# A change to a kernel

A Trainium2 kernel in raw Bass. Each change is traced through the code before it is run; then its result is given, and at the end why.

## The inputs

From the reference program:

~~~python
kernel_name = 'mk_conv_preact_d1_conv_nchw256_e9570a'
_drawn_inputs = setup_inputs
def setup_inputs(seed: int = 0):
    np.random.seed(seed)
    _w = jnp.asarray
    def _rec_inputs():
        import jax
        import jax.numpy as jnp
        _gk = jax.random.key(seed)
        x = -7.109e-05 + 0.9999 * jax.random.normal(jax.random.fold_in(_gk, 1), (16, 256, 128, 128), jnp.float32)
        return x
    x = _rec_inputs()
    def _L0_conv_setup():
        import jax, jax.numpy as jnp
        import numpy as np
        POS_IDX = np.array([0, 2, 4, 10, 14, 20, 22, 24])
        NEG_IDX = np.array([6, 7, 8, 11, 13, 16, 17, 18])
        def _build_rpdc_kernel(weight):
            C = weight.shape[0]
            w = weight.reshape(C, 1, 9)
            tap = w[:, :, 1:]
            buf = jnp.zeros((C, 1, 25), dtype=weight.dtype)
            buf = buf.at[:, :, POS_IDX].set(tap)
            buf = buf.at[:, :, NEG_IDX].set(-tap)
            return buf.reshape(C, 1, 5, 5)
        key = jax.random.key(seed)
        kx, kw = jax.random.split(key)
        x = jax.random.normal(kx, (16, 256, 128, 128), dtype=jnp.float32)
        weight = jax.random.normal(kw, (256, 1, 3, 3), dtype=jnp.float32) * 0.1
        return {'x': x, 'weight': weight}
    _L0_conv_all = _L0_conv_setup()
    _L0_conv_in = {k: v for k, v in _L0_conv_all.items() if k in ('weight', )}
    del _L0_conv_all
    return {
        "x": x,
        "L0_conv_weight": _L0_conv_in["weight"],
    }
def setup_inputs(seed=0):
    import zlib
    import numpy as np
    out = dict(_drawn_inputs(seed))
    spreads = {}
    factors = {}
    for name, (base, spread) in spreads.items():
        noise = np.random.default_rng([zlib.crc32(name.encode()), seed]).standard_normal(out[name].shape)
        drawn = base * np.exp(spread * noise) if base else spread * noise
        out[name] = jnp.asarray(drawn.astype(out[name].dtype))
    for name, factor in factors.items():
        out[name] = (out[name] * factor).astype(out[name].dtype)
    return out
~~~

## The kernel

This version passes the check below. Lines that stand in the diff are not repeated here, as marked.

~~~python
from contextlib import ExitStack
import numpy as np
# ... lines 3 to 46 stand in the diff
        def sb(name, shape, dt=F32):
# ... lines 48 to 460 stand in the diff
        m[:, wi, max(0, wi - 2 * HALO):min(OUTW, wi + 1)] = 1.0
    return m.reshape(P, -1)
def kernel(x, L0_conv_weight):
    import numpy as _np
    import concourse.bacc as _bacc
    from concourse import mybir as _mybir
    from concourse.bass_utils import run_bass_kernel_spmd as _run
    nc = _bacc.Bacc("TRN2", target_bir_lowering=False, num_devices=1)
    arrays = {
        "x_dram": _np.ascontiguousarray(x),
        "taps_dram": _np.ascontiguousarray(_np.asarray(L0_conv_weight).reshape(-1, TAPS + 1)[:, 1:].T),
        "tap_select_dram": tap_selection(),
        "band_mask_dram": band_positions(),
    }
    args = [nc.dram_tensor(n, a.shape, _mybir.dt.from_np(a.dtype), kind="ExternalInput").ap()
            for n, a in arrays.items()]
    out = nc.dram_tensor("out_dram", arrays["x_dram"].shape, _mybir.dt.float32, kind="ExternalOutput").ap()
    preact_conv(nc, *args, out)
    r = _run(nc, [arrays], core_ids=[0])
    return r.results[0]["out_dram"]
~~~

## The check

Each version is built for the chip and then run in the instruction-level simulator with its race detector on. The run must end, and the outputs must be finite and agree with the reference within bounds. A version can fail by a data race, a semaphore race, a deadlock, NaN or inf, wrong values, a read of memory that it has not written, or a refusal by the build. The simulator fills memory that was never written with NaN and refuses most reads of bytes that still belong to an earlier tile.

## Change 1, to the kernel above

~~~diff
--- before.py
+++ after.py
@@ -3,44 +3,41 @@
 import concourse.bass as bass
 from concourse import mybir
 F32 = mybir.dt.float32
-F32R = mybir.dt.float32r
 ALU = mybir.AluOpType
 ACT = mybir.ActivationFunctionType
 P = 128
 BLK = 32
 QR = P // BLK
+HP = P // 2
 HALO = 2
 OUTW = BLK - 2 * HALO
 TAPS = 8
 PERIOD = 5
-DH = 5
-DIAGS = DH + QR - 1
+DIAGS = 5 + QR - 1
+NJ = DIAGS * PERIOD
 CG = 8
 QB = 4
 SLOTS = 4
 PAIRS = CG // 2
 RING = 4
-AHEAD = 3
-BANKS = 2
 EPS = 1e-5
 POS = [0, 2, 4, 10, 14, 20, 22, 24]
 NEG = [6, 7, 8, 11, 13, 16, 17, 18]
-SCALE_STEPS = ["inverse", "square", "ratio", "scale"]
-def after(t, step):
-    return t * len(SCALE_STEPS) + (SCALE_STEPS.index(step) + 1)
+QUADRANTS = (0, 2, 1, 3)
+EVENT = 2
 def preact_conv(nc, x, taps, tap_select, band_mask, out):
     B, C, H, W = x.shape
     G = C // CG
     assert H == P and B // QB == SLOTS
     NBLK = -(-W // OUTW)
     WP = NBLK * OUTW
-    GAP = WP - W
     ROWS = QB * NBLK
     IS = BLK + 2
     HALF = ROWS // 2 * BLK
     REPS = -(-OUTW // PERIOD)
-    NJ = DH * PERIOD
     N_ALL = CG * H * W
+    IMG = CG * WP
+    ULEN = QB * IMG + 2 * HALO
     x_q = x.rearrange("(k b) (g c) (i q) w -> g k b q i c w", b=QB, c=CG, q=QR)
     out_q = out.rearrange("(k b) (g c) (i q) w -> g k b q i c w", b=QB, c=CG, q=QR)
     with ExitStack() as ctx:
@@ -48,413 +45,368 @@
             return ctx.enter_context(nc.sbuf_tensor(name, shape, dt))
         def sem(name):
             return ctx.enter_context(nc.semaphore(name))
-        SLOT = CG * QB * WP + 2 * HALO
-        xt = sb("xt", [P, SLOTS, SLOT])
-        patches = sb("patches", [P, 2, 2 * ROWS, IS])
-        hi = sb("hi", [P, RING, 2 * ROWS, IS], F32R)
-        lo = sb("lo", [P, RING, 2 * ROWS, IS], F32R)
+        xt = sb("xt", [P, SLOTS, QB, CG, WP])
+        u = sb("u", [P, 2, ULEN])
+        patches = sb("patches", [P, RING, 2 * ROWS, IS])
         z = sb("z", [P, 2, QB, CG // 2 * NBLK, BLK])
-        bands = sb("bands", [P, CG, 2, 3 * QR, BLK], F32R)
+        bands = sb("bands", [P, CG, 3 * QR, BLK])
         periods = sb("periods", [P, C, NJ])
-        per_hi = sb("per_hi", [P, CG, DIAGS * PERIOD], F32R)
-        per_lo = sb("per_lo", [P, CG, DIAGS * PERIOD], F32R)
         mask = sb("mask", [P, REPS * PERIOD])
         ones = sb("ones", [P, P])
         eps = sb("eps", [P, 1])
+        spare = sb("spare", [P, 1])
         sums = sb("sums", [P, 2, 2, QB])
-        mean = sb("mean", [P, SLOTS, QB])
-        var = sb("var", [P, QB])
+        minus_mean = sb("minus_mean", [P, SLOTS, QB])
         root = sb("root", [P, QB])
         inverse = sb("inverse", [P, QB])
-        square = sb("square", [P, QB])
-        ratio = sb("ratio", [P, QB])
-        spare = sb("spare", [P, 1])
-        scale = sb("scale", [P, SLOTS, QB])
-        scratch = xt[0:TAPS, SLOTS - 2:SLOTS].rearrange("p k n -> p (k n)")
+        scale = sb("scale", [P, QB])
+        shift = sb("shift", [P, QB])
+        scratch = xt[0:TAPS, SLOTS - 2:SLOTS].rearrange("p k b c w -> p (k b c w)")
         select_t = scratch[:, 0:NJ * P].rearrange("t (j k) -> t j k", j=NJ)
         taps_t = scratch[:, NJ * P:NJ * P + C]
-        conv = ctx.enter_context(nc.psum_tensor("conv", [P, BANKS, 2, 512], F32))
+        conv = ctx.enter_context(nc.psum_tensor("conv", [P, 2, 2, 512], F32))
         totals = ctx.enter_context(nc.psum_tensor("totals", [P, 512 // QB, QB], F32))
+        stat = ctx.enter_context(nc.psum_tensor("stat", [P, 512 // QB, QB], F32))
         unused = ctx.enter_context(nc.psum_tensor("unused", [P, CG, W], F32))
-        loaded = [sem(f"loaded{k}") for k in range(SLOTS)]
-        stored = sem("stored")
+        var, mean_p, half_p, ratio_p = (stat[:, j, :] for j in range(4))
+        loaded = [[sem(f"loaded{k}_{b}") for b in range(QB)] for k in range(SLOTS)]
+        stored = [sem(f"stored{b}") for b in range(QB)]
         consts_in = sem("consts_in")
         ones_set = sem("ones_set")
         zeros_set = sem("zeros_set")
+        bands_zeroed = sem("bands_zeroed")
         period_made = sem("period_made")
         period_kept = sem("period_kept")
-        per_hi_made = sem("per_hi_made")
-        per_lo_made = sem("per_lo_made")
-        band_hi_made = sem("band_hi_made")
-        band_lo_made = sem("band_lo_made")
+        band_made = sem("band_made")
         sum_made = sem("sum_made")
-        d2_made = sem("d2_made")
+        square_made = sem("square_made")
         totals_made = sem("totals_made")
         mean_made = sem("mean_made")
         root_made = sem("root_made")
-        scale_step = sem("scale_step")
-        border_set = sem("border_set")
+        inverse_made = sem("inverse_made")
+        half_made = sem("half_made")
+        ratio_made = sem("ratio_made")
+        scale_made = sem("scale_made")
+        shift_made = sem("shift_made")
+        u_made = sem("u_made")
         patches_made = sem("patches_made")
-        ends_set = sem("ends_set")
-        hi_made = sem("hi_made")
-        lo_made = sem("lo_made")
+        halo_begun = sem("halo_begun")
         conv_made = sem("conv_made")
-        bank_free = sem("bank_free")
+        z_made = sem("z_made")
         added = sem("added")
-        def x_cols(k, first, n):
-            at = xt[:, k, HALO + first:HALO + first + 1]
-            return bass.AP(tensor=at.tensor, offset=at.offset, ap=[at.ap[0], [CG * WP, QB], [WP, CG], [1, n]])
-        def slot_image(k, b):
-            return x_cols(k, 0, W)[:, b]
-        def bands_of(c, part):
-            return bands[:, c, part, QR - HALO:QR - HALO + DIAGS, 0:REPS * PERIOD].rearrange("p e (a r) -> p e a r", r=PERIOD)
-        def repeated(v):
-            return v.rearrange("p (e r) -> p e r", r=PERIOD).unsqueeze(2).broadcast_to([P, DIAGS, REPS, PERIOD])
-        def mask_of():
-            return mask[:, :].rearrange("p (a r) -> p a r", r=PERIOD).unsqueeze(1)\
-                .broadcast_to([P, DIAGS, REPS, PERIOD])
-        periods_g = periods[:, :, :].rearrange("p (g c) j -> p g c j", c=CG)
+        def image(k, b):
+            return xt[:, k, b, :, 0:W]
+        def u_image(buf, b):
+            at = u[:, buf, b * IMG + HALO:(b + 1) * IMG + HALO]
+            return at.rearrange("p (c w) -> p c w", w=WP)[:, :, 0:W]
         block = ctx.enter_context(nc.Block())
         @block.sync
         def _(sp):
-            def load(g, k):
-                for b in range(QB):
-                    for q in range(QR):
-                        sp.dma_start(slot_image(k, b)[q * BLK:(q + 1) * BLK], x_q[g, k, b, q])\
-                            .then_inc(loaded[k], 16)
-            def store(g, k):
+            def load(g, k, b):
+                for q in QUADRANTS:
+                    sp.dma_start(image(k, b)[q * BLK:(q + 1) * BLK], x_q[g, k, b, q])\
+                        .then_inc(loaded[k][b], 16)
+            def store(g, k, b):
                 t = g * SLOTS + k
-                for b in range(QB):
-                    sp.wait_ge(added, (t * 2 + 1) * QB + b + 1)
-                    for q in range(QR):
-                        sp.dma_start(out_q[g, k, b, q], slot_image(k, b)[q * BLK:(q + 1) * BLK])\
-                            .then_inc(stored, 16)
-                sp.wait_ge(stored, (t * 16 + 16) * QB * QR)
+                sp.wait_ge(added, (t * 2 + 1) * QB + b + 1)
+                for q in QUADRANTS:
+                    sp.dma_start(out_q[g, k, b, q], image(k, b)[q * BLK:(q + 1) * BLK])\
+                        .then_inc(stored[b], 16)
+            def reload(g, k, b):
+                sp.wait_ge(stored[b], (g * SLOTS + k + 1) * 16 * QR)
+                load(g + 1, k, b)
             sp.dma_start(select_t, tap_select).then_inc(consts_in, 16)
             sp.dma_start(taps_t, taps).then_inc(consts_in, 16)
             sp.dma_start(mask[:, :], band_mask).then_inc(consts_in, 16)
             for k in range(SLOTS):
                 if k == SLOTS - 2:
                     sp.wait_ge(period_made, NJ)
-                load(0, k)
+                for b in range(QB):
+                    load(0, k, b)
             with sp.Fori(0, G - 1) as g:
                 for k in range(SLOTS):
-                    store(g, k)
-                    load(g + 1, k)
+                    store(g, k, 0)
+                    store(g, k, 1)
+                    reload(g, k, 0)
+                    store(g, k, 2)
+                    reload(g, k, 1)
+                    store(g, k, 3)
+                    reload(g, k, 2)
+                    reload(g, k, 3)
             for k in range(SLOTS):
-                store(G - 1, k)
+                for b in range(QB):
+                    store(G - 1, k, b)
+            for b in range(QB):
+                sp.wait_ge(stored[b], G * SLOTS * 16 * QR)
         @block.tensor
         def _(pe):
-            pe.wait_ge(consts_in, 48)
-            for j in range(NJ):
-                if j >= 2 * BANKS:
-                    pe.wait_ge(period_kept, j - 2 * BANKS + 1)
-                nc.tensor.matmul(conv[:, j // 2 % BANKS, j % 2, 0:C], select_t[:, j, :], taps_t,
-                                 start=True, stop=True).then_inc(period_made, 1)
-            pe.wait_ge(ones_set, 2)
-            def total(k, what):
-                nc.tensor.matmul(totals[:, what, :], ones[:, :], sums[:, k % 2, what, :], start=True, stop=True)\
+            def pair_of(k, c):
+                return patches[:, (k * PAIRS + c // 2) % RING].rearrange("p (b n) i -> p b n i", b=QB)
+            def above(k, c, half, start, stop):
+                return nc.tensor.matmul(
+                    conv[:, c % 2, half, 0:HALF], bands[HP:P, c, 2 * QR:3 * QR, :],
+                    pair_of(k, c)[HP:P, half * 2:half * 2 + 2, c % 2 * NBLK:(c % 2 + 1) * NBLK, 0:BLK],
+                    start=start, stop=stop)
+            def below(k, c, half, start, stop):
+                return nc.tensor.matmul(
+                    conv[:, c % 2, half, 0:HALF], bands[0:HP, c, 0:QR, :],
+                    pair_of(k, c)[0:HP, half * 2:half * 2 + 2, c % 2 * NBLK:(c % 2 + 1) * NBLK, 2:2 + BLK],
+                    start=start, stop=stop)
+            def centre(k, c, half):
+                return nc.tensor.matmul(
+                    conv[:, c % 2, half, 0:HALF], bands[:, c, QR:2 * QR, :],
+                    pair_of(k, c)[:, half * 2:half * 2 + 2, c % 2 * NBLK:(c % 2 + 1) * NBLK, 1:1 + BLK],
+                    start=False, stop=False)
+            def begin(t, k, c, g, fresh):
+                if k == 0:
+                    pe.wait_ge(band_made, g * CG + c + 1)
+                if c % 2 == 0:
+                    pe.wait_ge(patches_made, t * PAIRS + c // 2 + 1)
+                if not fresh:
+                    pe.wait_ge(z_made, t * CG + c - 1)
+                below(k, c, 0, True, False).then_inc(halo_begun, 1)
+                above(k, c, 1, True, False).then_inc(halo_begun, 1)
+            def finish(n, k, c):
+                pe.wait_ge(halo_begun, n * 2 + 2)
+                below(k, c, 1, False, True)
+                above(k, c, 0, False, True).then_inc(conv_made, 1)
+            def total(e, what):
+                nc.tensor.matmul(totals[:, what, :], ones[:, :], sums[:, e % 2, what, :], start=True, stop=True)\
                     .then_inc(totals_made, 1)
             def quads(g, first, last):
                 for k in range(SLOTS):
                     t = g * SLOTS + k
                     for c in range(CG):
-                        if k == 0:
-                            pe.wait_ge(band_hi_made, g * CG + c + 1)
-                            pe.wait_ge(band_lo_made, g * CG + c + 1)
-                        if c % 2 == 0:
-                            pe.wait_ge(lo_made, t * PAIRS + c // 2 + 1)
-                        pe.wait_ge(bank_free, t * CG + c + 1)
-                        n = 0
-                        for shift in (1, 0, -1):
-                            e = QR * (1 - shift)
-                            for part, moving in ((0, hi), (0, lo), (1, hi)):
-                                pair = moving[:, (k * PAIRS + c // 2) % RING].rearrange(
-                                    "p (b n) i -> p b n i", b=QB)
-                                for half in range(2):
-                                    mm = nc.tensor.matmul(
-                                        conv[:, c % BANKS, half, 0:HALF],
-                                        bands[:, c, part, e:e + QR, :],
-                                        pair[:, half * (QB // 2):(half + 1) * (QB // 2),
-                                             c % 2 * NBLK:(c % 2 + 1) * NBLK, 1 + shift:1 + shift + BLK],
-                                        start=(n == 0), stop=(n == 8))
-                                n += 1
-                        mm.then_inc(conv_made, 1)
-                        if c == 0:
-                            pe.wait_ge(d2_made, t * QB + QB)
-                            if last and k + 1 >= SLOTS:
+                        if not (first and k == 0 and c == 0):
+                            finish(t * CG + c - 1, (k if c else k - 1) % SLOTS, (c - 1) % CG)
+                        begin(t, k, c, g, first and k == 0 and c < 2)
+                        for half in range(2):
+                            centre(k, c, half)
+                        if c == EVENT and not (last and k == SLOTS - 1):
+                            pe.wait_ge(square_made, (t + 2) * QB)
+                            if last and k == SLOTS - 2:
                                 total(k, slice(0, 1))
                             else:
-                                pe.wait_ge(sum_made, (t + 1) * QB + QB)
+                                pe.wait_ge(sum_made, (t + 3) * QB)
                                 total(k, slice(0, 2))
+            pe.wait_ge(consts_in, 48)
+            for j in range(NJ):
+                if j >= 4 and j % 2 == 0:
+                    pe.wait_ge(period_kept, j // 2 - 1)
+                nc.tensor.matmul(conv[:, j // 2 % 2, 0, j % 2 * C:(j % 2 + 1) * C], select_t[:, j, :], taps_t,
+                                 start=True, stop=True).then_inc(period_made, 1)
+            pe.wait_ge(ones_set, 2)
             pe.wait_ge(sum_made, QB)
-            total(-1, slice(1, 2))
+            total(0, slice(1, 2))
+            pe.wait_ge(square_made, QB)
+            pe.wait_ge(sum_made, 2 * QB)
+            total(1, slice(0, 2))
+            pe.wait_ge(period_kept, NJ // 2)
             quads(0, True, False)
             with pe.Fori(1, G - 1) as g:
                 quads(g, False, False)
             quads(G - 1, False, True)
+            finish(G * SLOTS * CG - 1, SLOTS - 1, CG - 1)
         @block.scalar
         def _(act):
-            def sum_x(t, g, k, images):
-                act.wait_ge(loaded[k % SLOTS], (g * 16 + 16) * QB * QR)
-                for b in images:
-                    if b > 0:
-                        act.wait_ge(sum_made, t * QB + b)
-                    elif not isinstance(t, int) or t > 0:
-                        act.wait_ge(d2_made, t * QB)
-                    nc.scalar.activation(unused[:, :, :], slot_image(k % SLOTS, b), ACT.Identity,
-                                         accum_out=sums[:, (k - 1) % 2, 1, b:b + 1]).then_inc(sum_made, 1)
+            def sum_x(t, g, k, b):
+                act.wait_ge(loaded[k % SLOTS][b], (g * 16 + 16) * QR)
+                if not isinstance(t, int) or t >= 2:
+                    act.wait_ge(totals_made, t - 1)
+                if b > 0:
+                    act.wait_ge(sum_made, t * QB + b)
+                elif not isinstance(t, int) or t > 0:
+                    act.wait_ge(square_made, t * QB)
+                nc.scalar.activation(unused[:, :, :], image(k % SLOTS, b), ACT.Identity,
+                                     accum_out=sums[:, k % 2, 1, b:b + 1]).then_inc(sum_made, 1)
             def make_mean(t, k):
                 act.wait_ge(totals_made, t + 1)
-                nc.scalar.activation(mean[:, k % SLOTS, :], totals[:, 1, :], ACT.Identity, scale=1.0 / N_ALL)\
+                nc.scalar.activation(minus_mean[:, k % SLOTS, :], totals[:, 1, :], ACT.Identity, scale=-1.0 / N_ALL)\
                     .then_inc(mean_made, 1)
-            def set_border(t, k):
-                act.wait_ge(mean_made, t + 1)
-                m = mean[:, k % SLOTS, :].unsqueeze(2).unsqueeze(3)
-                nc.scalar.activation(x_cols(k % SLOTS, W, GAP), m.broadcast_to([P, QB, CG, GAP]), ACT.Identity)\
-                    .then_inc(border_set, 1)
-                act.wait_ge(border_set, t * 2 + 1)
-                nc.scalar.activation(x_cols(k % SLOTS, -HALO, HALO)[:, :, 0:1], m.broadcast_to([P, QB, 1, HALO]),
-                                     ACT.Identity).then_inc(border_set, 1)
-            def squares(t, k, images):
-                act.wait_ge(mean_made, t + 1)
-                for b in images:
-                    if b > 0:
-                        act.wait_ge(d2_made, t * QB + b)
-                    nc.scalar.activation(unused[:, :, :], slot_image(k % SLOTS, b), ACT.Square,
-                                         bias=mean[:, k % SLOTS, b:b + 1], scale=-1.0,
-                                         accum_out=sums[:, k % 2, 0, b:b + 1]).then_inc(d2_made, 1)
-            def take_root(t, first):
+            def squares(t, k, b):
+                if b > 0:
+                    act.wait_ge(square_made, t * QB + b)
+                else:
+                    act.wait_ge(mean_made, t + 1)
+                    act.wait_ge(sum_made, t * QB + QB)
+                nc.scalar.activation(unused[:, :, :], image(k % SLOTS, b), ACT.Square,
+                                     bias=minus_mean[:, k % SLOTS, b:b + 1],
+                                     accum_out=sums[:, (k - 1) % 2, 0, b:b + 1]).then_inc(square_made, 1)
+            def take_root(t, k):
                 act.wait_ge(totals_made, t + 2)
-                if not first:
-                    act.wait_ge(scale_step, after(t - 1, "scale"))
-                nc.scalar.activation(var[:, :], totals[:, 0, :], ACT.Identity, bias=eps[:, :], scale=1.0 / N_ALL)\
+                if not isinstance(t, int) or t >= 1:
+                    act.wait_ge(shift_made, t)
+                nc.scalar.activation(var, totals[:, 0, :], ACT.Identity, bias=eps[:, :], scale=1.0 / N_ALL)\
                     .then_inc(root_made, 1)
+                nc.scalar.activation(mean_p, minus_mean[:, k % SLOTS, :], ACT.Identity).then_inc(root_made, 1)
                 nc.scalar.activation(root[:, :], totals[:, 0, :], ACT.Sqrt, bias=eps[:, :], scale=1.0 / N_ALL)\
                     .then_inc(root_made, 1)
-            def ends(n, buffer, k, quad):
-                if not isinstance(n, int) or n >= 2:
-                    act.wait_ge(lo_made, n - 1)
-                act.wait_ge(mean_made, quad + 1)
-                m = mean[:, k % SLOTS, :].unsqueeze(2).unsqueeze(3).broadcast_to([P, QB, 2 * NBLK, 2])
-                v = patches[:, buffer].rearrange("p (b n) i -> p b n i", b=QB)
-                nc.scalar.activation(v[:, :, :, 0:IS:IS - 1], m, ACT.Identity).then_inc(ends_set, 1)
-            def split_hi(n, slot, quad):
-                if slot % PAIRS < 2:
-                    ends(n, slot % PAIRS, slot // PAIRS, quad)
-                    act.wait_ge(ends_set, quad * 2 + slot % PAIRS + 1)
-                act.wait_ge(patches_made, n + 1)
-                if not isinstance(n, int) or n >= RING:
-                    act.wait_ge(bank_free, (n - RING) * 2 + 2 + BANKS)
-                nc.scalar.activation(hi[:, slot % RING], patches[:, slot % 2], ACT.Identity).then_inc(hi_made, 1)
-            def round_periods(g):
-                if not isinstance(g, int) or g >= 1:
-                    act.wait_ge(band_hi_made, g * CG)
-                    act.wait_ge(per_lo_made, g * QR)
-                for q in range(QR):
-                    part = slice(q * BLK, (q + 1) * BLK)
-                    nc.scalar.activation(per_hi[part, :, q * PERIOD:q * PERIOD + NJ], periods_g[part, g],
-                                         ACT.Identity).then_inc(per_hi_made, 1)
-            def quads(g, first, last):
+            def normalize(t, k, b):
+                act.wait_ge(shift_made, t + 1)
+                if not isinstance(t, int) or t >= 2:
+                    act.wait_ge(patches_made, (t - 1) * PAIRS)
+                nc.scalar.activation(u_image(k % 2, b), image(k % SLOTS, b), ACT.Identity,
+                                     scale=scale[:, b:b + 1], bias=shift[:, b:b + 1]).then_inc(u_made, 1)
+            def after_event(t, g, k, left):
+                if left >= 1:
+                    take_root(t + 1, k + 1)
+                if left >= 2:
+                    make_mean(t + 2, k + 2)
+                    squares(t + 2, k + 2, 0)
+                    squares(t + 2, k + 2, 1)
+                if left >= 1:
+                    for b in range(QB):
+                        normalize(t + 1, k + 1, b)
+                if left >= 2:
+                    squares(t + 2, k + 2, 2)
+                    squares(t + 2, k + 2, 3)
+                if left >= 3:
+                    for b in range(QB):
+                        sum_x(t + 3, g + (k + 3) // SLOTS, k + 3, b)
+            def quads(g, last):
                 nc.scalar.activation(spare[:, :], ones[:, 0:1], ACT.Sqrt)
                 for k in range(SLOTS):
-                    t = g * SLOTS + k
-                    ahead = not (last and k + 1 >= SLOTS)
-                    for p in range(PAIRS):
-                        if not (last and k * PAIRS + p + AHEAD >= SLOTS * PAIRS):
-                            split_hi(t * PAIRS + p + AHEAD, k * PAIRS + p + AHEAD, t + (p + AHEAD) // PAIRS)
-                        half = range(p % 2 * (QB // 2), (p % 2 + 1) * (QB // 2))
-                        if p == 0:
-                            take_root(t, first and k == 0)
-                        if p == 0 and ahead:
-                            make_mean(t + 1, k + 1)
-                            set_border(t + 1, k + 1)
-                        if p < 2 and ahead:
-                            squares(t + 1, k + 1, half)
-                        if p >= 2 and not (last and k + 2 >= SLOTS):
-                            sum_x(t + 2, g + (k + 2) // SLOTS, k + 2, half)
-                    if k == SLOTS - 2 and not last:
-                        round_periods(g + 1)
-            sum_x(0, 0, 0, range(QB))
-            act.wait_ge(zeros_set, SLOTS + 3)
-            act.wait_ge(period_kept, NJ)
-            round_periods(0)
+                    after_event(g * SLOTS + k, g, k, SLOTS - 1 - k if last else SLOTS)
             act.wait_ge(ones_set, 2)
+            nc.scalar.activation(spare[:, :], ones[:, 0:1], ACT.Sqrt)
+            for b in range(QB):
+                sum_x(0, 0, 0, b)
             make_mean(0, 0)
-            set_border(0, 0)
-            split_hi(0, 0, 0)
-            squares(0, 0, range(QB))
-            for n in range(1, AHEAD):
-                split_hi(n, n, 0)
-            sum_x(1, 0, 1, range(QB))
-            quads(0, True, False)
-            with act.Fori(1, G - 1) as g:
-                quads(g, False, False)
-            quads(G - 1, False, True)
+            for b in range(QB):
+                squares(0, 0, b)
+            for b in range(QB):
+                sum_x(1, 0, 1, b)
+            after_event(-1, -1, -1, SLOTS)
+            with act.Fori(0, G - 1) as g:
+                quads(g, False)
+            quads(G - 1, True)
         @block.gpsimd
         def _(pool):
-            nc.gpsimd.memset(bands[:, :, :, :, :].bitcast(F32), 0.0).then_inc(zeros_set, 1)
-            for k in range(SLOTS - 2):
-                nc.gpsimd.memset(xt[:, k, CG * QB * WP:], 0.0).then_inc(zeros_set, 1)
-            nc.gpsimd.memset(per_hi[:, :, :].bitcast(F32), 0.0).then_inc(zeros_set, 1)
-            nc.gpsimd.memset(per_lo[:, :, :].bitcast(F32), 0.0).then_inc(zeros_set, 1)
-            def rest_of_periods(g):
-                if not isinstance(g, int) or g >= 1:
-                    pool.wait_ge(band_lo_made, g * CG)
-                    pool.wait_ge(lo_made, (g * SLOTS - 1) * PAIRS + AHEAD)
-                for q in range(QR):
-                    if q > 0:
-                        pool.wait_ge(per_lo_made, g * QR + q)
-                    pool.wait_ge(per_hi_made, g * QR + q + 1)
-                    part, at = slice(q * BLK, (q + 1) * BLK), slice(q * PERIOD, q * PERIOD + NJ)
-                    nc.gpsimd.tensor_tensor(per_lo[part, :, at], periods_g[part, g],
-                                            per_hi[part, :, at].bitcast(F32), ALU.subtract)\
-                        .then_inc(per_lo_made, 1)
-            def band_lo(g, c):
-                pool.wait_ge(per_lo_made, g * QR + QR)
-                nc.gpsimd.tensor_tensor(bands_of(c, 1), mask_of(), repeated(per_lo[:, c, :].bitcast(F32)),
-                                        ALU.mult).then_inc(band_lo_made, 1)
-            def rest(n, slot):
-                pool.wait_ge(hi_made, n + 1)
-                nc.gpsimd.tensor_tensor(lo[:, slot % RING], patches[:, slot % 2],
-                                        hi[:, slot % RING].bitcast(F32), ALU.subtract).then_inc(lo_made, 1)
+            nc.gpsimd.memset(bands[:, :, :, :], 0.0).then_inc(bands_zeroed, 1)
+            def band(g, c):
+                made = bands[:, c, QR - HALO:QR - HALO + DIAGS, 0:REPS * PERIOD].rearrange(
+                    "p e (a r) -> p e a r", r=PERIOD)
+                weights = periods[:, :, :].rearrange("p (g c) j -> p g c j", c=CG)[:, g, c, :].rearrange(
+                    "p (e r) -> p e r", r=PERIOD).unsqueeze(2).broadcast_to([P, DIAGS, REPS, PERIOD])
+                where = mask[:, :].rearrange("p (a r) -> p a r", r=PERIOD).unsqueeze(1).broadcast_to(
+                    [P, DIAGS, REPS, PERIOD])
+                nc.gpsimd.tensor_tensor(made, where, weights, ALU.mult).then_inc(band_made, 1)
+            def add(t, k, half, b):
+                pool.wait_ge(z_made, t * CG + (half + 1) * (CG // 2))
+                result = xt[:, k, b, half * (CG // 2):(half + 1) * (CG // 2), :].rearrange(
+                    "p c (n w) -> p (c n) w", w=OUTW)
+                nc.gpsimd.tensor_tensor(result, result, z[:, half, b, :, 0:OUTW], ALU.add).then_inc(added, 1)
             def quads(g, first, last):
                 for k in range(SLOTS):
                     t = g * SLOTS + k
+                    if not (first and k == 0):
+                        for b in range(QB):
+                            add(t - 1, (k - 1) % SLOTS, 1, b)
+                    if k == 0 and not first:
+                        for c in range(CG // 2, CG):
+                            pool.wait_ge(conv_made, (t - 1) * CG + c + 1)
+                            band(g, c)
+                    for b in range(QB):
+                        add(t, k, 0, b)
                     if k == SLOTS - 1 and not last:
-                        rest_of_periods(g + 1)
-                        pool.wait_ge(per_lo_made, (g + 2) * QR)
-                    for p in range(PAIRS):
-                        n, slot = t * PAIRS + p + AHEAD, k * PAIRS + p + AHEAD
-                        if not (last and slot >= SLOTS * PAIRS):
-                            rest(n, slot)
-                        if k == SLOTS - 1 and not last and p > 0:
-                            pool.wait_ge(conv_made, t * CG + 2 * p)
-                            band_lo(g + 1, 2 * p - 2)
-                            band_lo(g + 1, 2 * p - 1)
-                        if k == 0 and p == 0 and not first:
-                            pool.wait_ge(conv_made, t * CG)
-                            band_lo(g, CG - 2)
-                            band_lo(g, CG - 1)
+                        for c in range(CG // 2):
+                            pool.wait_ge(conv_made, t * CG + c + 1)
+                            band(g + 1, c)
             pool.wait_ge(consts_in, 48)
-            pool.wait_ge(period_made, NJ)
-            for k in range(SLOTS - 2, SLOTS):
-                nc.gpsimd.memset(xt[:, k, CG * QB * WP:], 0.0).then_inc(zeros_set, 1)
-            pool.wait_ge(zeros_set, SLOTS + 3)
-            rest_of_periods(0)
-            band_lo(0, 0)
-            band_lo(0, 1)
-            rest(0, 0)
-            for c in range(2, CG):
-                band_lo(0, c)
-            for n in range(1, AHEAD):
-                rest(n, n)
+            pool.wait_ge(period_kept, NJ // 2)
+            pool.wait_ge(bands_zeroed, 1)
+            for c in range(CG):
+                band(0, c)
+            pool.wait_ge(zeros_set, 5)
             quads(0, True, False)
             with pool.Fori(1, G - 1) as g:
                 quads(g, False, False)
             quads(G - 1, False, True)
+            for b in range(QB):
+                add(G * SLOTS - 1, SLOTS - 1, 1, b)
         @block.vector
         def _(dve):
-            def scale_of(t, k, step):
-                if step == "inverse":
-                    dve.wait_ge(root_made, t * 2 + 2)
-                    nc.vector.reciprocal(inverse[:, :], root[:, :]).then_inc(scale_step, 1)
-                if step == "square":
-                    dve.wait_ge(scale_step, after(t, "inverse"))
-                    nc.vector.scalar_tensor_tensor(out=square[:, :], in0=inverse[:, :], scalar=-0.5, in1=inverse[:, :],
-                                                   op0=ALU.mult, op1=ALU.mult).then_inc(scale_step, 1)
-                if step == "ratio":
-                    dve.wait_ge(scale_step, after(t, "square"))
-                    nc.vector.tensor_tensor(ratio[:, :], square[:, :], var[:, :], ALU.mult).then_inc(scale_step, 1)
-                if step == "scale":
-                    dve.wait_ge(scale_step, after(t, "ratio"))
-                    nc.vector.scalar_tensor_tensor(out=scale[:, k % SLOTS, :], in0=ratio[:, :], scalar=1.5,
-                                                   in1=inverse[:, :], op0=ALU.add, op1=ALU.mult)\
-                        .then_inc(scale_step, 1)
-            def to_patches(n, slot, quad):
-                k, c = slot // PAIRS % SLOTS, slot % PAIRS * 2
-                if not isinstance(n, int) or n >= 2:
-                    dve.wait_ge(lo_made, n - 1)
-                dve.wait_ge(border_set, quad * 2 + 2)
-                first = xt[:, k, c * WP:c * WP + 1]
+            def scale_of(t):
+                dve.wait_ge(root_made, t * 3 + 3)
+                nc.vector.reciprocal(inverse[:, :], root[:, :]).then_inc(inverse_made, 1)
+                dve.wait_ge(inverse_made, t + 1)
+                nc.vector.scalar_tensor_tensor(out=half_p, in0=var, scalar=-0.5, in1=inverse[:, :],
+                                               op0=ALU.mult, op1=ALU.mult).then_inc(half_made, 1)
+                dve.wait_ge(half_made, t + 1)
+                nc.vector.tensor_tensor(ratio_p, half_p, inverse[:, :], ALU.mult).then_inc(ratio_made, 1)
+                dve.wait_ge(ratio_made, t + 1)
+                nc.vector.scalar_tensor_tensor(out=scale[:, :], in0=ratio_p, scalar=1.5, in1=inverse[:, :],
+                                               op0=ALU.add, op1=ALU.mult).then_inc(scale_made, 1)
+                dve.wait_ge(scale_made, t + 1)
+                nc.vector.tensor_tensor(shift[:, :], mean_p, scale[:, :], ALU.mult).then_inc(shift_made, 1)
+            def to_patches(n, slot, t, k, p):
+                if not isinstance(n, int) or n >= RING:
+                    dve.wait_ge(conv_made, (n - RING) * 2 + 2)
+                if p == 0:
+                    dve.wait_ge(u_made, t * QB + QB)
+                first = u[:, k % 2, p * 2 * WP:p * 2 * WP + 1]
                 src = bass.AP(tensor=first.tensor, offset=first.offset,
-                              ap=[first.ap[0], [CG * WP, QB], [OUTW, 2 * NBLK], [1, BLK]])
-                nc.vector.transpose(patches[:, slot % 2, :, 1:1 + BLK], src).then_inc(patches_made, 1)
+                              ap=[first.ap[0], [IMG, QB], [OUTW, 2 * NBLK], [1, BLK]])
+                nc.vector.transpose(patches[:, slot % RING, :, 1:1 + BLK], src).then_inc(patches_made, 1)
             def from_patches(t, k, c, first):
                 dve.wait_ge(conv_made, t * CG + c + 1)
                 if c == 0 and not (first and k == 0):
-                    dve.wait_ge(added, (t * 2 - 1) * QB)
+                    dve.wait_ge(added, t * 2 * QB - QB)
                 if c == CG // 2 and not (first and k == 0):
                     dve.wait_ge(added, t * 2 * QB)
                 at = c % (CG // 2) * NBLK
-                dst = z[:, c // (CG // 2), :, at:at + NBLK, :]
-                nc.vector.transpose(dst, conv[:, c % BANKS, :, 0:HALF]).then_inc(bank_free, 1)
-            def add(t, k, half, b):
-                if half == 0 and b == 0:
-                    dve.wait_ge(scale_step, after(t, "scale"))
-                dve.wait_ge(bank_free, t * CG + (half + 1) * (CG // 2) + BANKS)
-                at = (b * CG + half * (CG // 2)) * WP + HALO
-                result = xt[:, k, at:at + CG // 2 * WP].rearrange("p (n w) -> p n w", w=OUTW)
-                nc.vector.scalar_tensor_tensor(out=result, in0=z[:, half, b, :, 0:OUTW], scalar=scale[:, k, b:b + 1],
-                                               in1=result, op0=ALU.mult, op1=ALU.add).then_inc(added, 1)
-            def band_hi(g, c):
-                dve.wait_ge(per_hi_made, g * QR + QR)
-                nc.vector.tensor_tensor(bands_of(c, 0), mask_of(), repeated(per_hi[:, c, :].bitcast(F32)), ALU.mult)\
-                    .then_inc(band_hi_made, 1)
+                nc.vector.transpose(z[:, c // (CG // 2), :, at:at + NBLK, :], conv[:, c % 2, :, 0:HALF])\
+                    .then_inc(z_made, 1)
             def quads(g, first, last):
                 for k in range(SLOTS):
                     t = g * SLOTS + k
+                    end = last and k == SLOTS - 1
                     for c in range(CG):
-                        if c % 2 == 0 and not (last and k * PAIRS + c // 2 + AHEAD >= SLOTS * PAIRS):
-                            to_patches(t * PAIRS + c // 2 + AHEAD, k * PAIRS + c // 2 + AHEAD,
-                                       t + (c // 2 + AHEAD) // PAIRS)
                         from_patches(t, k, c, first)
-                        if c == 3:
-                            scale_of(t, k, "square")
-                        if k == SLOTS - 1 and not last:
-                            band_hi(g + 1, c)
-                        if c % 2 == 1:
-                            for b in (c % (CG // 2) - 1, c % (CG // 2)):
-                                if c >= CG // 2:
-                                    add(t, k, 0, b)
-                                elif not (first and k == 0):
-                                    add(t - 1, (k - 1) % SLOTS, 1, b)
-                        if c == 2:
-                            scale_of(t, k, "inverse")
-                        if c == 3:
-                            scale_of(t, k, "ratio")
-                        if c == 4:
-                            scale_of(t, k, "scale")
-                if last:
-                    for b in range(QB):
-                        add(t, k, 1, b)
+                        if c == EVENT and not end:
+                            scale_of(t + 1)
+                        if c % 2 == 0 and not (end and c == CG - 2):
+                            p = c // 2 + 1
+                            to_patches(t * PAIRS + p, k * PAIRS + p, t + p // PAIRS, k + p // PAIRS, p % PAIRS)
             nc.vector.memset(ones[:, :], 1.0).then_inc(ones_set, 1)
             nc.vector.memset(eps[:, :], EPS).then_inc(ones_set, 1)
+            first = u[:, :, HALO + W:HALO + W + 1]
+            nc.vector.memset(bass.AP(tensor=first.tensor, offset=first.offset,
+                                     ap=[first.ap[0], [ULEN, 2], [WP, QB * CG], [1, WP - W]]), 0.0)\
+                .then_inc(zeros_set, 1)
+            nc.vector.memset(bass.AP(tensor=u[:, 0, 0:1].tensor, offset=u[:, 0, 0:1].offset,
+                                     ap=[first.ap[0], [ULEN, 2], [ULEN - HALO, 2], [1, HALO]]), 0.0)\
+                .then_inc(zeros_set, 1)
+            nc.vector.memset(patches[:, :, :, 0:IS:IS - 1], 0.0).then_inc(zeros_set, 1)
+            nc.vector.memset(xt[:, 0:SLOTS - 2, :, :, W:WP], 0.0).then_inc(zeros_set, 1)
             dve.wait_ge(consts_in, 48)
-            for j in range(NJ):
-                dve.wait_ge(period_made, j + 1)
-                nc.vector.tensor_copy(periods[:, :, j], conv[:, j // 2 % BANKS, j % 2, 0:C]).then_inc(period_kept, 1)
-            dve.wait_ge(zeros_set, SLOTS + 3)
-            for c in range(CG):
-                band_hi(0, c)
-            for n in range(AHEAD):
-                to_patches(n, n, 0)
-            dve.sem_inc(bank_free, BANKS)
+            for j in range(0, NJ, 2):
+                dve.wait_ge(period_made, j + 2)
+                made = conv[:, j // 2 % 2, 0, :].rearrange("p (j c) -> p c j", j=2)
+                nc.vector.tensor_copy(periods[:, :, j:j + 2], made).then_inc(period_kept, 1)
+            nc.vector.memset(xt[:, SLOTS - 2:SLOTS, :, :, W:WP], 0.0).then_inc(zeros_set, 1)
+            scale_of(0)
+            dve.wait_ge(zeros_set, 5)
+            to_patches(0, 0, 0, 0, 0)
             quads(0, True, False)
             with dve.Fori(1, G - 1) as g:
                 quads(g, False, False)
             quads(G - 1, False, True)
 def tap_selection():
-    s = np.zeros((TAPS, DH, PERIOD, QR, BLK), np.float32)
-    for d in range(DH):
+    s = np.zeros((TAPS, DIAGS, PERIOD, QR, BLK), np.float32)
+    for e in range(DIAGS):
         for r in range(PERIOD):
-            for wi in range(BLK):
-                at = 5 * (DH - 1 - d) + (wi - r) % PERIOD
-                if at in POS:
-                    s[POS.index(at), d, r, :, wi] = 1.0
-                if at in NEG:
-                    s[NEG.index(at), d, r, :, wi] = -1.0
-    return s.reshape(TAPS, DH * PERIOD, P)
+            for q in range(QR):
+                d = e - q
+                if not 0 <= d < 5:
+                    continue
+                for wi in range(BLK):
+                    at = 5 * (4 - d) + (wi - r) % PERIOD
+                    if at in POS:
+                        s[POS.index(at), e, r, q, wi] = 1.0
+                    if at in NEG:
+                        s[NEG.index(at), e, r, q, wi] = -1.0
+    return s.reshape(TAPS, NJ, P)
 def band_positions():
     m = np.zeros((QR, BLK, -(-OUTW // PERIOD) * PERIOD), np.float32)
     for wi in range(BLK):
~~~

### Trace

1. The hunks, in order.
 - Constants: F32R, DH, BANKS and AHEAD go. HP=64, DIAGS=8, NJ=40, IMG=8·140=1120, ULEN=4484, EVENT=2 come.
 - Buffers: `xt` is reshaped. `u` is new. `patches` has 4 slots. `hi`, `lo` and the split bands go. `minus_mean`, `shift` and PSUM `stat` come.
 - Semaphores: `loaded` and `stored` become per image. `u_made`, `z_made`, `halo_begun`, `square_made` and others come.
 - sync: stores interleave with reloads.
 - tensor: fp32 matmuls, with half-height halo matmuls in `begin` and `finish`.
 - scalar: sums, squares, root, `normalize`, gathered in `after_event`.
 - gpsimd: bands and the residual add. vector: scales, transposes, memsets.
 - `tap_selection`: 8 diagonals over all quarters.

2. Space. In bytes per partition: xt 4·4·8·140·4=71680, u 35872, patches 21760, z 20480, bands 12288, periods 40960, mask 120, ones 512, and a few hundred for the small tensors. That is about 203,900, some 9 KB under about 208 KiB. PSUM: conv 4 banks, totals 1, stat 1, unused 2, which is 8. The scratch needs 40·128+256=5376 floats, and slots 2 and 3 hold 8960. It fits.

3. Does vector read two PSUM tensors in one instruction? `scale_of` pairs `var` with `inverse`, `half_p` with `inverse`, `ratio_p` with `inverse`, and `mean_p` with `scale`. Each pair has one PSUM input. The Trainium skill's PSUM page allows at most one, and these outputs are fp32. Gpsimd touches only SBUF. Legal.

4. Is the `stat` bank used by scalar and vector at once? Scalar writes `var` and `mean_p` in `take_root(t)`, after `act.wait_ge(shift_made, t)`, the last vector step of t-1. Vector begins after `root_made` 3t+3, which covers all three increments. Ordered both ways.

5. Set-up. Period matmuls j=0..39 write bank `j // 2 % 2`, half 0. For j=4 the wait is `period_kept` 1, the copy of j=0,1 from that same bank. Vector waits `period_made` j+2. Before `quads`, tensor waits `period_kept` 20. `zeros_set` reaches 5: four early memsets and one for slots 2 and 3. Vector waits for 5 before its first transpose and gpsimd before its first add. The patch edge columns and `u` gaps are therefore written before use.

6. The statistics. `total(0, ...)` makes `totals_made` 1, `total(1, ...)` makes 2, and the event of t makes t+3. `sum_x(t)` fills column t%2 and `squares(t)` column (t-1)%2. Event t reads column t%2, holding sums of t+2 and squares of t+1. That agrees with `make_mean` waiting t+1 and `take_root` waiting t+2. At t=0 the event needs `square_made` 8 and `sum_made` 12, so quad 2 must be summed before it. The scalar prologue must therefore run `sum_x` for quad 2.

7. That prologue call is `after_event(-1, -1, -1, SLOTS)`. With t=-1, g=-1, k=-1, left=4 it runs `take_root(0, 0)`, `make_mean(1, 1)`, `squares(1, 1, ·)`, `normalize(0, 0, ·)`, and then `sum_x(t + 3, g + (k + 3) // SLOTS, k + 3, b)`.
 The arguments are t=2, group -1 + 2//4 = -1, k=2. Does `sum_x` still wait for the load? It does `act.wait_ge(loaded[k % SLOTS][b], (g * 16 + 16) * QR)`, which is (-16+16)·4 = 0. The wait on `loaded[2][b]` is for 0 and passes at once. The full load is 4 DMAs of 16, which needs 64.

8. Compare the loop. At g=0, k=0 the call gives `sum_x(3, 0 + 3//4, 3, b)`: group 0, wait 64, right. At k=1 it gives group 1, slot 0, wait 128, right. At g=30, k=3 it is group 31, wait 32·64, right. A prologue written as group -1 with k=3 would have reached group 0; with k=-1 it stays at -1. Only quad 2 loses its wait.

9. Does another wait order the slot 2 loads before that read? Sync issues `load(0, 2, b)` after `period_made` 40, as four DMAs per image incrementing `loaded[2][b]`. Scalar's other waits in the prologue are `ones_set`, `loaded[0]`, `loaded[1]`, `totals_made`, `square_made`, `sum_made`, `mean_made`, `shift_made`. None comes from a DMA into slot 2. `loaded[1][3]` at 64 does not speak for slot 2, whose loads sync issues only after those of slot 1. `totals_made` follows the period matmuls, but those only permit the loads to begin. So `image(2, b)` is read by the Identity activation while DMAs write the same bytes, with nothing ordering the two.

10. Could the read meet something worse than late data? Slot 2 is also scratch for `select_t` on partitions 0 to 7, and its other partitions are unwritten until the load. A really early read would be a read of memory that it has not written. Scalar first does the sums and squares of quads 0 and 1 and a normalize, some twenty image passes with part of them after the period matmuls, so the bytes have probably landed by then. The values may be right while the order is missing. That favours a race report over a refused read of unwritten memory.

11. The tensor pipeline. `begin` for n waits `z_made` n-1, meaning the conv in that bank pair two channels earlier has been copied out. `finish(n)` waits `halo_begun` 2n+2, both first half-height matmuls, before the row halves exchange banks. The concurrent row tiles, partitions 0-63 and 64-127, target different halves, which are different banks. The accumulation groups start once per bank. No finding.

12. Adds and stores. Half 1 of t takes `added` positions (2t+1)·4+b+1, which the store waits for. Reload waits `stored[b]` (4g+k+1)·64, the sum of all earlier stores of image b. The add overwrites `xt` only after `z_made`, which descends from `u_made` and hence from the normalize that read it. Patch reuse waits `conv_made` (n-4)·2+2. These close.

13. Weighing. One fault stands: the zero-valued wait in the prologue's `sum_x(2, -1, 2, b)`, present on every schedule. The race detector should meet the scalar read of slot 2 against the load DMAs as unordered. A read of an unloaded slot, memory that it has not written, is the second possibility, needing slow loads. The forecast is a data race.

Verdict before the run: it fails with a data race (chance of passing: 6 in 100).

### Result

The version failed with a data race.

~~~text
RaceCondition: Single-core race (core 0)
READ(xt) without proper synchronization with prior op WRITE(xt) that updates loaded2_0 to 16, but this READ only waited on loaded2_0 >= 0. The prior op is SDMA packets on HWDGE queue of SP (qSPDynamicHW) engines 0,1,2,3,4,5,6,7,8,9,10,11,12,13,14,15 (#35 on engine 0).
Prior Instruction I-88 :  SP DMACopy wait:S[period_made]>=40 out=[dt.float32@xt_set+8960:[[17920, 32], [140, 8], [1, 128]]] in=[dt.float32@x_dram_set+33554432:[[512, 32], [16384, 8], [1, 128]]] queue=qSPDynamicHW mode=Copy oob_is_err=True cce_op=AluOpType.bypass single_packet=False ant_dge_precooked=True  update:S[loaded2_0]+=16
Current Instruction I-2246 : ACT Activation wait:S[square_made]>=8 out=[dt.float32@unused_set:[[1024, 128], [1, 1024]], dt.float32@sums_set+4:[[16, 128], [1, 1]]] in=[dt.float32@xt_set+8960:[[17920, 128], [140, 8], [1, 128]], 0, 1, 0] func=ActivationFunctionType.Identity  update:S[sum_made]++1
~~~

## Trying a fix

Steps 7 to 9 found this fault: `after_event(-1, -1, -1, SLOTS)` gives `sum_x` group -1, hence `loaded2_0 >= 0` in I-2246, while load I-88 counts to 64 over four quarters. The prologue must pass group 0, since `(k + 3) // SLOTS` is already 0 there; only `sum_x` uses it.

~~~diff
--- before.py
+++ after.py
@@ -277,5 +277,5 @@
             for b in range(QB):
                 sum_x(1, 0, 1, b)
-            after_event(-1, -1, -1, SLOTS)
+            after_event(-1, 0, -1, SLOTS)
             with act.Fori(0, G - 1) as g:
                 quads(g, False)
~~~

The four reads of quad 2 now wait for `loaded[2][b]` at 64, the full count of one image, and the loop calls stay as they were. No deadlock should follow: the slot 2 loads need only `period_made` 40, which needs neither scalar nor the first quad. No buffer grows. The remaining risk is a second race hidden by the early stop, such as in the tensor row tiles or the shared `totals` bank; their printed waits appear to close. Chance of passing: 85 in 100.

The patched version passed the check.

The run confirms that the patched version passes, with no second fault reported; it was not run on a chip. It does not test the values that the early read would have given. The patch cures the fault: it restores the load wait and gives up no part of the change. "load I-88 counts to 64 over four quarters" is wrong: I-88 is one DMA that adds 16, and four such DMAs make 64.

## Why change 1 failed

The deciding rule is on the Trainium skill's DMA page: only the full completion count shows that the data has landed. Before the change the prologue called `sum_x(0, 0, 0, range(QB))` and `sum_x(1, 0, 1, range(QB))` with group 0 written out, and quad 2 was summed only inside `quads`, where `g` starts at 0.

A chip would be exposed too, since a late load lets the sum read old bytes. How often that happens was not run; twenty image passes come first on the scalar engine, but they do not order the read after the load.

The trace in hindsight. Steps 7 to 9 decided it and hold: the group of -1, the wait for 0 against the 64 needed, and no other wait tied to the slot 2 loads. Step 10 rests on a guess about timing ("the bytes have probably landed by then"); the result settles only that the race report came first, not whether the values would have been right. The message names image 0, and step 7's arithmetic covers all four images alike. The patched version passed, which agrees with step 13 that one fault stood.

To carry over. When a prologue reuses a loop helper with negative starting indices, evaluate each wait threshold it produces: a group index of -1 that floor division does not lift back to 0 turns a load wait into a wait for 0.
